# A change to a kernel

A Trainium2 kernel in raw Bass. Each change is traced through the code before it is run; then its result is given, and at the end why.

## The inputs

From the reference program:

~~~python
kernel_name = 'mk_adaln_d2_jaxref_r8_8f4403'
~~~

The reference program's inputs, by name, type and shape:

~~~text
L0_attn_x: float32 [2, 1024, 128]
L0_attn_w_qkv: float32 [384, 128]
L0_attn_w_proj: float32 [128, 128]
L0_attn_b_proj: float32 [128]
L0_attn_lambda_q1: float32 [4]
L0_attn_lambda_k1: float32 [4]
L0_attn_lambda_q2: float32 [4]
L0_attn_lambda_k2: float32 [4]
L0_attn_sub_norm_w: float32 [8]
L0_ffn_Wqkv: float32 [6, 128, 3072]
L0_ffn_q_scale: float32 [6, 64]
L0_ffn_k_scale: float32 [6, 64]
L0_ffn_Wo: float32 [6, 1024, 128]
L0_ffn_ln_g: float32 [6, 128]
L0_ffn_ln_b: float32 [6, 128]
L0_ffn_W1: float32 [6, 128, 682]
L0_ffn_b1: float32 [6, 682]
L0_ffn_W2: float32 [6, 341, 128]
L0_ffn_b2: float32 [6, 128]
L0_c: float32 [2, 128]
L0_wmod: float32 [128, 768]
L1_attn_Wq: float32 [128, 1024]
L1_attn_Wk: float32 [128, 1024]
L1_attn_Wv: float32 [128, 1024]
L1_attn_Wo: float32 [1024, 128]
L1_attn_bo: float32 [128]
L1_ffn_router_indices: int32 [256, 2]
L1_ffn_routing_weights: float32 [256, 8]
L1_ffn_gate_up_proj: float32 [8, 128, 256]
L1_ffn_gate_up_proj_bias: float32 [8, 256]
L1_ffn_down_proj: float32 [8, 128, 128]
L1_ffn_down_proj_bias: float32 [8, 128]
L1_c: float32 [2, 128]
L1_wmod: float32 [128, 768]
~~~

## The kernel

This version passes the check below. Parts that the changes do not touch are left out, as marked.

~~~python
from contextlib import ExitStack
import numpy as np
import concourse.bass as bass
from concourse import mybir
ALU = mybir.AluOpType
ACT = mybir.ActivationFunctionType
AX = mybir.AxisListType
F32 = mybir.dt.float32
BF16 = mybir.dt.bfloat16
I32 = mybir.dt.int32
ds = bass.ds
P = 128
# ... lines 13 to 18 left out
HEADS_B, DH, W = 16, 64, 32
INNER = HEADS_B * DH
# ... lines 21 to 48 left out
def rotary_constants():
    half = np.arange(0, DH, 2, dtype=np.float32)
    inv_freq = (1.0 / np.float32(10000.0) ** (half / np.float32(DH))).astype(np.float32)
# ... lines 52 to 54 left out
    base = ((half + np.float32(0.4 * DH)) / np.float32(1.4 * DH)).astype(np.float32)
# ... lines 56 to 59 left out
    sin[:, :DH // 2] *= -1
    inv = np.float32(1.0) / scale
    table = np.stack([cos * scale, sin * scale, cos * inv, sin * inv]).astype(np.float32)
    return np.ascontiguousarray(table.reshape(4, TILES_PER_BATCH, P, DH).transpose(2, 0, 1, 3))
# ... lines 64 to 66 left out
    before = np.where(k >= a, 0.0, -1e30)
# ... lines 68 to 74 left out
def layer_norm(nc, tag, res, src, dst, scale, shift, groups, width, eps, update=None, staggered=False):
    mean_mat, ident = res["mean_mat"], res["ident"]
    chunks = width // P
    with nc.cleanup_on_exit(), ExitStack() as ctx:
        def sb(name, shape, dt=F32):
            return ctx.enter_context(nc.sbuf_tensor(tag + name, shape, dt))
        def sem(name):
            return nc.alloc_semaphore(tag + name)
        centred = [sb(f"centred{i}", [P, width]) for i in range(2)]
        square = [sb(f"square{i}", [P, width]) for i in range(2)]
        sd = [sb(f"sd{i}", [P, chunks]) for i in range(2)]
        inv_sd = [sb(f"inv_sd{i}", [P, chunks]) for i in range(2)]
        normed = [sb(f"normed{i}", [P, width]) for i in range(2)]
# ... lines 88 to 102 left out
        def _(pe):
            for n, (at, batch) in enumerate(groups):
# ... lines 105 to 107 left out
                pe.matmul(ps_mean[n % 2][:, 0:width], mean_mat[:], src[:, at:at + width], start=True, stop=True).then_inc(mean_ready, 1)
# ... lines 109 to 131 left out
        def _(dve):
            for n, (at, batch) in enumerate(groups):
                if update is None:
                    dve.sem_inc(updated, 1)
                else:
                    other, gain = update
                    dve.scalar_tensor_tensor(out=src[:, at:at + width], in0=other[:, at:at + width], scalar=gain[:, batch:batch + 1],
                                             in1=src[:, at:at + width], op0=ALU.mult, op1=ALU.add).then_inc(updated, 1)
            def centre(n):
# ... lines 141 to 144 left out
                dve.tensor_tensor(centred[n % 2][:], src[:, at:at + width], ps_mean[n % 2][:, 0:width], ALU.subtract).then_inc(centred_ready, 1)
            centre(0)
            for n, (at, batch) in enumerate(groups):
# ... lines 148 to 154 left out
                dve.tensor_tensor(normed[n % 2][:], centred[n % 2][:], ps_spread[n % 2][:, 0:width], ALU.mult).then_inc(normed_ready, 1)
                dve.wait_ge(normed_ready, n + 1)
                if staggered:
                    dve.tensor_scalar(dst[0:64, at:at + width], normed[n % 2][0:64], scale[0:64, batch:batch + 1], shift[0:64, batch:batch + 1],
                                      ALU.mult, ALU.add)
                    dve.tensor_scalar(dst[64:P, at + 1:at + 1 + width], normed[n % 2][64:P], scale[64:P, batch:batch + 1], shift[64:P, batch:batch + 1],
                                      ALU.mult, ALU.add).then_inc(done, 1)
                else:
                    dve.tensor_scalar(dst[:, at:at + width], normed[n % 2][:], scale[:, batch:batch + 1], shift[:, batch:batch + 1],
                                      ALU.mult, ALU.add).then_inc(done, 1)
STATE_GROUPS = [(group_column(n), n // 2) for n in range(GROUPS)]
def load_and_modulate(nc, res, x_in, consts_in, c_in, wmod_in):
    x, ident, mod = res["x"], res["ident"], res["mod"]
    with nc.cleanup_on_exit(), ExitStack() as ctx:
        def sb(name, shape, dt=F32):
            return ctx.enter_context(nc.sbuf_tensor("p_" + name, shape, dt))
        def sem(name):
            return nc.alloc_semaphore("p_" + name)
# ... lines 173 to 238 left out
        def _(dve):
# ... lines 240 to 255 left out
            dve.tensor_scalar(mod[:, :, 1::3, :], raw[:, :, 1::3, :], 1.0, None, ALU.add).then_inc(steps, 1)
# ... lines 257 to 260 left out
            dve.scalar_tensor_tensor(out=mod[:, :, 2::3, :], in0=sign[:], scalar=-1.0, in1=size[:], op0=ALU.add, op1=ALU.mult).then_inc(steps, 1)
def project_maps(nc, res, h, ins):
    ident = res["ident"]
    terms_q, terms_k, v_aug = res["terms_q"], res["terms_k"], res["v_aug"]
    with nc.cleanup_on_exit(), ExitStack() as ctx:
        def sb(name, shape, dt=F32):
            return ctx.enter_context(nc.sbuf_tensor("q_" + name, shape, dt))
        def sem(name):
            return nc.alloc_semaphore("q_" + name)
# ... lines 270 to 298 left out
        def _(sp):
            sp.dma_start(w_rows[:, 0:3, :], ins["L0_attn_w_qkv"].rearrange("(a p) n -> p a n", p=P)).then_inc(loaded, 16)
            sp.dma_start(w_rows[:, 3, :], ins["L0_attn_w_proj"]).then_inc(loaded, 16)
            for i, name in enumerate(("q1", "k1", "q2", "k2")):
# ... lines 303 to 306 left out
            for i, (to, names) in enumerate(((terms_q, TERMS_Q), (terms_k, TERMS_K))):
# ... lines 308 to 311 left out
                for t, name in enumerate(names):
# ... lines 313 to 355 left out
        def _(dve):
# ... lines 357 to 370 left out
            dve.tensor_reduce(lam_sums[:], lam_products[:], AX.X, ALU.add).then_inc(lam_steps, 1)
# ... lines 372 to 374 left out
            dve.tensor_scalar(res["minus_lam"][:], res["minus_lam"][:], -LAMBDA_INIT, None, ALU.add).then_inc(lam_steps, 1)
# ... lines 376 to 378 left out
def join_maps(nc, res):
    x, joined, head_mean, ident = res["x"], res["joined"], res["head_mean"], res["ident"]
    with nc.cleanup_on_exit(), ExitStack() as ctx:
        def sb(name, shape, dt=F32):
            return ctx.enter_context(nc.sbuf_tensor("j_" + name, shape, dt))
        def sem(name):
            return nc.alloc_semaphore("j_" + name)
# ... lines 386 to 426 left out
        def _(dve):
# ... lines 428 to 432 left out
            def join(n):
# ... lines 434 to 439 left out
                dve.scalar_tensor_tensor(out=diff[n % 2][:], in0=mean[n % 2][:, 1], scalar=res["minus_lam"][:, 0:1], in1=mean[n % 2][:, 0],
                                         op0=ALU.mult, op1=ALU.add).then_inc(diff_ready, 1)
# ... lines 442 to 454 left out
            def update(n):
                at = group_column(n)
                dve.wait_ge(gated_ready, n + 1)
                dve.tensor_tensor(x[:, at:at + GROUP], x[:, at:at + GROUP], gated[n % 2][:], ALU.add).then_inc(x_ready, 1)
# ... lines 459 to 537 left out
def attention_maps(nc, res):
    terms_q, terms_k, v_aug, joined, ident = res["terms_q"], res["terms_k"], res["v_aug"], res["joined"], res["ident"]
    ident_b = res["ident_b"]
    with nc.cleanup_on_exit(), ExitStack() as ctx:
# ... lines 542 to 545 left out
        def sem(name):
            return nc.alloc_semaphore("a_" + name)
# ... lines 548 to 680 left out
        def _(pe):
# ... lines 682 to 706 left out
            def weigh(w):
# ... lines 708 to 714 left out
                for place, (side, half) in enumerate(((1, 0), (1, 1), (0, 0), (0, 1))):
# ... lines 716 to 749 left out
        def _(dve):
            for u in range(UNITS * PAIRS_A):
# ... lines 752 to 755 left out
                dve.tensor_reduce(minus_max[p % 2][:, side, 0, qt:qt + 1], ps_max[u % 2][:], AX.X, ALU.max, negate=True).then_inc(max_taken, 1)
def exp_of(n):
    return 2 * (n // 3) + (n % 3 == 2)
def local_blocks(nc, res, wts):
    y, z, ident, ident_b, mean_mat = res["y"], res["z"], res["ident"], res["ident_b"], res["mean_mat"]
    rope_base, band, inner_tile = res["rope_base"], res["band"], res["inner_tile"]
    PAIRS = HEADS_B // 2
    with nc.cleanup_on_exit(), ExitStack() as ctx:
        def sb(name, shape, dt=F32):
            return ctx.enter_context(nc.sbuf_tensor("b_" + name, shape, dt))
        def pb(name, shape, dt=F32):
            return ctx.enter_context(nc.psum_tensor("b_" + name, shape, dt))
        def sem(name):
            return nc.alloc_semaphore("b_" + name)
        w_qkv = sb("w_qkv", [P, 2 * 3 * INNER])
        w_o = sb("w_o", [P, PAIRS, D])
        w_1 = sb("w_1", [P, 2 * MLP])
        w_2 = sb("w_2", [P, 3, D])
        bias_1 = sb("bias_1", [P, 6])
        vecs = sb("vecs", [P, 3])
        head_scale = sb("head_scale", [P, 4, DH])
        rope = sb("rope", [P, 2 * 4 * TILES_PER_BATCH, DH])
        xs = [sb(f"xs{i}", [P, P]) for i in range(2)]
        square_q = sb("square_q", [P, INNER])
        square_k = sb("square_k", [P, INNER])
        rot_q = sb("rot_q", [P, HEADS_B, DH])
        rot_k = sb("rot_k", [P, HEADS_B, DH])
        turned_q = sb("turned_q", [P, HEADS_B, DH])
        turned_k = sb("turned_k", [P, HEADS_B, DH])
        norm2 = sb("norm2", [P, 2 * HEADS_B])
        unused = sb("unused", [P, 1])
        norm = sb("norm", [P, 2 * HEADS_B])
        floored = sb("floored", [P, 2 * HEADS_B])
        inv_norm = sb("inv_norm", [P, 2 * HEADS_B])
        qT = sb("qT", [P, PAIRS, P])
        kT = [sb(f"kT{i}", [P, PAIRS, 2, W + P]) for i in range(2)]
        v = [sb(f"v{i}", [P, INNER]) for i in range(2)]
        v_edge = [sb(f"v_edge{i}", [P, INNER]) for i in range(2)]
        probs = sb("probs", [P, HEADS_B, 2, W])
        row_max = sb("row_max", [P, HEADS_B])
        row_sum = sb("row_sum", [P, HEADS_B])
        inv_sum = sb("inv_sum", [P, HEADS_B])
        packed = sb("packed", [P, HEADS_B, W])
        packed_own = sb("packed_own", [P, HEADS_B, W])
        probsT = sb("probsT", [P, P // W, HEADS_B, W])
        edgeT = sb("edgeT", [P, HEADS_B, W])
        outT = sb("outT", [P, PAIRS, P])
        centred = sb("centred", [P, GROUP])
        square_z = sb("square_z", [P, GROUP])
        sd = sb("sd", [P, GROUP // P])
        inv_sd = sb("inv_sd", [P, GROUP // P])
        scaled = sb("scaled", [P, GROUP])
        xn = sb("xn", [P, 2, GROUP])
        gelu = sb("gelu", [P, 3, GROUP])
        gated = sb("gated", [P, 3, GROUP])
        psQ = pb("psQ", [P, INNER])
        psK = pb("psK", [P, INNER])
        psS = pb("psS", [P, INNER])
        psD = [pb(f"psD{i}", [P, 512]) for i in range(2)]
        ps_gate = [psQ[:, 0:512], psQ[:, 512:1024], psK[:, 0:512]]
        ps_up = [psK[:, 512:1024], psS[:, 0:512], psS[:, 512:1024]]
        ps_norm = [psS[:, 512:1024], psD[1][:]]
        ps_y = [psD[0][:], psK[:, 0:512]]
        zeroed = sem("zeroed")
        w_qkv_in = sem("w_qkv_in")
        w_o_in = sem("w_o_in")
        scales_in = sem("scales_in")
        w_mlp_in = sem("w_mlp_in")
        rope_ready = sem("rope_ready")
        xs_ready = sem("xs_ready")
        q_ready = sem("q_ready")
        k_ready = sem("k_ready")
        v_half = sem("v_half")
        v_held = sem("v_held")
# ... lines 830 to 835 stand in the diff
        inv_norm_ready = sem("inv_norm_ready")
        parts_q_ready = sem("parts_q_ready")
        parts_k_ready = sem("parts_k_ready")
        sum_q_ready = sem("sum_q_ready")
        sum_k_ready = sem("sum_k_ready")
        unit_q_ready = sem("unit_q_ready")
        unit_k_ready = sem("unit_k_ready")
        qT_half = sem("qT_half")
        kT_half = sem("kT_half")
        qT_held = sem("qT_held")
        kT_held = sem("kT_held")
        kT_old = sem("kT_old")
        scores_ready = sem("scores_ready")
        max_ready = sem("max_ready")
        shifted_ready = sem("shifted_ready")
        exp_ready = sem("exp_ready")
        sum_ready = sem("sum_ready")
        inv_sum_ready = sem("inv_sum_ready")
        probs_ready = sem("probs_ready")
        packed_ready = sem("packed_ready")
        packed_own_ready = sem("packed_own_ready")
        back_placed = sem("back_placed")
        own_placed = sem("own_placed")
        out_half = sem("out_half")
        outT_held = sem("outT_held")
        wo_ready = sem("wo_ready")
        z_ready = sem("z_ready")
        mean_ready = sem("mean_ready")
        centred_ready = sem("centred_ready")
        square_z_ready = sem("square_z_ready")
        var_ready = sem("var_ready")
        sd_ready = sem("sd_ready")
        inv_sd_ready = sem("inv_sd_ready")
        spread_ready = sem("spread_ready")
        scaled_ready = sem("scaled_ready")
        xn_ready = sem("xn_ready")
        gate_ready = sem("gate_ready")
        up_ready = sem("up_ready")
        gelu_ready = sem("gelu_ready")
        gated_ready = sem("gated_ready")
        mlp_ready = sem("mlp_ready")
        y_ready = sem("y_ready")
        T8 = TILES_PER_BATCH
        LAST = DEPTH - 1
        TABLES = 4 * T8
        def tile_at(b, s, lag):
            return (b * T8 + s - lag) % TILES if isinstance(s, int) else b * T8 + s - lag
        def column(t):
            return t * P + t // T8 + 1
        def first_half(l, b):
            return isinstance(l, int) and l == 0 and b == 0
        def stream(eng, step, middle=None, mlp=None):
            def half(l, b, first=False):
                step(l, b, 0, 0, (0,) if first else (0, 1, 2))
                at = l * TILES + b * T8
                if first:
                    step(l, b, 1, 1, (0, 1))
                else:
                    step(l, b, 1, 1, (0, 1, 2), (l - 1 + b, 1 - b, at))
                if middle:
                    middle(l, b)
                if mlp and not first:
                    mlp(l - 1 + b, 1 - b, at + 2, at)
                with eng.Fori(1, T8 // 2) as turn:
                    step(l, b, 2 * turn, 0, (0, 1, 2))
                    step(l, b, 2 * turn + 1, 1, (0, 1, 2))
            half(0, 0, True)
            half(0, 1)
            with eng.Fori(1, LAST) as l:
                half(l, 0)
                half(l, 1)
# ... lines 907 to 914 left out
        def _(sp):
# ... lines 916 to 923 left out
            def load_scales(l):
                for i, name in ((0, "q_scale"), (2, "k_scale")):
                    row = wts[name][ds(l, 1)]
                    sp.dma_start(head_scale[:, i, :], row.to_broadcast([P, DH])).then_inc(scales_in, 16)
                    sp.dma_start(head_scale[:, i + 1, 0:DH // 2], row[:, DH // 2:DH].to_broadcast([P, DH // 2])).then_inc(scales_in, 16)
                    sp.dma_start(head_scale[:, i + 1, DH // 2:DH], row[:, 0:DH // 2].to_broadcast([P, DH // 2])).then_inc(scales_in, 16)
            def load_mlp(l):
                sp.dma_start(w_1[:], wts["W1"][ds(l, 1)].rearrange("o p n -> p (o n)")).then_inc(w_mlp_in, 16)
                w2 = wts["W2"][ds(l, 1)].rearrange("o m n -> (o m) n")
                for c, (lo, size) in enumerate(CHUNKS):
                    sp.dma_start(w_2[0:size, c, :], w2[lo:lo + size, :]).then_inc(w_mlp_in, 16)
                for half in range(2):
                    b1 = wts["b1"][ds(l, 1)].rearrange("o n -> (o n)")
                    for c, (lo, size) in enumerate(CHUNKS):
                        sp.dma_start(bias_1[0:size, 3 * half + c:3 * half + c + 1],
                                     b1[half * MLP + lo:half * MLP + lo + size].rearrange("(p o) -> p o", o=1)).then_inc(w_mlp_in, 16)
                for i, name in enumerate(("ln_g", "ln_b", "b2")):
# ... lines 941 to 948 left out
                    if 2 in lags:
                        sp.wait_ge(out_half, 2 * (T - 1))
                    sp.dma_start(edgeT[P - W:P], packed[0:W]).then_inc(back_placed, 16)
                    for j in range(1, P // W):
                        sp.dma_start(probsT[W * j - W:W * j, j], packed[W * j:W * j + W]).then_inc(back_placed, 16)
                    sp.wait_ge(packed_own_ready, T)
                    for j in range(P // W):
                        sp.dma_start(probsT[W * j:W * j + W, j], packed_own[W * j:W * j + W]).then_inc(own_placed, 16)
                if b == 0 and not isinstance(s, int) and not (isinstance(l, int) and l == LAST):
                    load_qkv_part(l + 1, (l + 1) % 2, s - 2)
            def middle(l, b):
                if b == 1:
                    return
                start = isinstance(l, int) and l == 0
                if not start:
                    sp.wait_ge(wo_ready, TILES * l)
                    load_o(l)
                    sp.wait_ge(y_ready, GROUPS * l)
                    load_mlp(l)
                else:
                    sp.wait_ge(rope_ready, 4)
                if not (isinstance(l, int) and l == LAST):
                    load_scales(l + 1)
            load_qkv(0, 0)
            load_scales(0)
            load_o(0)
            load_mlp(0)
            sp.wait_ge(zeroed, 9)
            stream(sp, step, middle)
        @block.gpsimd
        def _(pool):
            pool.memset(kT[0][:], 0.0).then_inc(zeroed, 1)
            pool.memset(kT[1][:], 0.0).then_inc(zeroed, 1)
            pool.memset(v[1][:], 0.0).then_inc(zeroed, 1)
            pool.memset(probsT[:], 0.0).then_inc(zeroed, 1)
            pool.memset(edgeT[:], 0.0).then_inc(zeroed, 1)
            for i in range(2):
                pool.memset(v_edge[i][:], 0.0).then_inc(zeroed, 1)
            pool.wait_ge(zeroed, 7)
            for b in range(BATCHES):
                pool.memset(y[64:P, column(b * T8):column(b * T8) + 1], 0.0).then_inc(zeroed, 1)
            pool.wait_ge(zeroed, 9)
            def tokens_of(t, par):
                pool.tensor_copy(xs[par][:], y[:, ds(column(t), P)]).then_inc(xs_ready, 1)
            def tables(l):
                pool.wait_ge(scales_in, 16 * 6 * (l + 1))
                for i in range(4):
                    pool.tensor_tensor(rope[:, ds(l % 2 * TABLES + i * T8, T8), :], rope_base[:, i],
                                       head_scale[:, i:i + 1, :].to_broadcast([P, T8, DH]), ALU.mult).then_inc(rope_ready, 1)
            def middle(l, b):
                if b == 1 and not (isinstance(l, int) and l == LAST):
                    tables(l + 1)
            def step(l, b, s, par, lags, ahead=None):
                T = l * TILES + b * T8 + s
                def add(rot, turned, parts, added):
                    pool.wait_ge(parts, 2 * T + 2)
                    pool.tensor_tensor(turned[:], rot[:], turned[:], ALU.add).then_inc(added, 1)
                def unit(rot, turned, added, ready, used, lo):
                    pool.wait_ge(added, T + 1)
                    pool.wait_ge(inv_norm_ready, T + 1)
                    pool.wait_ge(used, 2 * T)
                    pool.tensor_tensor(rot[:], turned[:], inv_norm[:, lo:lo + HEADS_B].unsqueeze(2).to_broadcast([P, HEADS_B, DH]),
                                       ALU.mult).then_inc(ready, 1)
                if 2 in lags:
                    if 0 in lags:
                        after_tables = b == 1 and not isinstance(s, int) and not (isinstance(l, int) and l == LAST)
                        pool.wait_ge(rope_ready, 4 * (l + 2) if after_tables else 4 * (l + 1))
                if 0 in lags:
                    if 1 in lags:
                        pool.wait_ge(v_half, 2 * T)
                    if not isinstance(s, int):
# ... lines 1020 to 1025 stand in the diff
                if 1 in lags:
                    pool.wait_ge(inv_sum_ready, T)
                    for c in range(2):
                        pool.tensor_tensor(probs[:, :, c, :], probs[:, :, c, :],
                                           inv_sum[:].unsqueeze(2).to_broadcast([P, HEADS_B, W]), ALU.mult).then_inc(probs_ready, 1)
                if 0 in lags:
                    pool.wait_ge(sum_k_ready, T + 1)
                    for half in range(2):
                        heads = slice(8 * half, 8 * half + 8)
                        pool.wait_ge(inv_norm_ready, T + 1)
                        pool.wait_ge(kT_half, 2 * T)
                        pool.tensor_tensor(rot_k[:, heads], turned_k[:, heads],
                                           inv_norm[:, HEADS_B + 8 * half:HEADS_B + 8 * half + 8].unsqueeze(2).to_broadcast([P, 8, DH]),
                                           ALU.mult).then_inc(unit_k_ready, 1)
            tokens_of(0, 0)
            tables(0)
            stream(pool, step, middle)
        @block.scalar
        def _(act):
            act.wait_ge(zeroed, 9)
            def norm_start(l, b, n):
                G = l * GROUPS + 2 * b + n
                act.wait_ge(centred_ready, G + 1)
                act.wait_ge(var_ready, G)
                act.activation(square_z[:], centred[:], ACT.Square).then_inc(square_z_ready, 1)
            def norm_end(l, b, n):
                G = l * GROUPS + 2 * b + n
                act.wait_ge(var_ready, G + 1)
                act.activation(sd[:], ps_norm[n][:, 0:4], ACT.Sqrt, bias=res["eps"][:, 0:1]).then_inc(sd_ready, 1)
                act.wait_ge(scaled_ready, G + 1)
                act.activation(xn[:, n, :], scaled[:], ACT.Identity, bias=vecs[:, 1:2]).then_inc(xn_ready, 1)
            def step(l, b, s, par, lags, ahead=None):
                T = l * TILES + b * T8 + s
                if 1 in lags:
                    act.wait_ge(scores_ready, T - 1)
                    act.wait_ge(kT_held, 4 * (T - 1))
                    act.activation(kT[1 - par][:, :, :, 0:W].rearrange("p a s k -> p (a s) k"),
                                   kT[par][:, :, :, P:P + W].rearrange("p a s k -> p (a s) k"),
                                   ACT.Copy, scale=inner_tile[:, ds(tile_at(b, s, 1), 1)]).then_inc(kT_old, 1)
                    for half in range(2):
                        act.wait_ge(qT_half, 2 * (T - 1) + half + 1)
                        act.activation(qT[:, 4 * half:4 * half + 4, :].rearrange("p a b -> p (a b)"), psD[half][:], ACT.Copy).then_inc(qT_held, 1)
                if 0 in lags:
                    act.wait_ge(q_ready, T + 1)
                    act.wait_ge(norm2_ready, 2 * T)
                    act.activation(square_q[:], psQ[:], ACT.Square).then_inc(square_q_ready, 1)
                    act.wait_ge(k_ready, T + 1)
                    act.activation(square_k[:], psK[:], ACT.Square).then_inc(square_k_ready, 1)
                if 1 in lags:
                    for half in range(2):
                        act.wait_ge(kT_half, 2 * (T - 1) + half + 1)
                        for side in range(2):
                            rows = slice(64 * side, 64 * side + 64)
                            act.activation(kT[1 - par][rows, 4 * half:4 * half + 4, side, W:W + P],
                                           psD[half][rows, :].rearrange("p (a b) -> p a b", b=P), ACT.Copy).then_inc(kT_held, 1)
                if 0 in lags:
                    act.wait_ge(norm2_ready, 2 * T + 2)
                    act.wait_ge(floored_ready, T)
                    act.activation(norm[:], norm2[:], ACT.Sqrt).then_inc(norm_ready, 1)
                def out_copy(half):
                    act.wait_ge(wo_ready, T - 2)
                    act.wait_ge(out_half, 2 * (T - 2) + half + 1)
                    act.activation(outT[:, 4 * half:4 * half + 4, :].rearrange("p a b -> p (a b)"), psD[half][:], ACT.Copy).then_inc(outT_held, 1)
                if 1 in lags:
                    act.activation(unused[:], res["eps"][:, 0:1], ACT.Exp)
                if 2 in lags:
                    out_copy(0)
                    out_copy(1)
                if 1 in lags:
                    act.wait_ge(shifted_ready, T)
                    act.activation(probs[:], probs[:], ACT.Exp, scale=QK_SCALE).then_inc(exp_ready, 1)
                if ahead:
# ... lines 1098 to 1108 left out
            def mlp(l, b, begun, ended):
                for n in range(2):
                    G = l * GROUPS + 2 * b + n
                    act.wait_ge(gated_ready, 3 * G)
                    for c, (lo, size) in enumerate(CHUNKS):
# ... lines 1114 to 1120 left out
        def _(pe):
# ... lines 1122 to 1138 left out
            def step(l, b, s, par, lags, ahead=None):
# ... lines 1140 to 1143 left out
                def turn(src, unit, parts, held, done):
                    for half in range(2):
                        pe.wait_ge(unit, parts * (T - 1) + half % parts + 1)
# ... lines 1147 to 1152 left out
                def project(ps, ready, used, squared, lo):
                    pe.wait_ge(used, 2 * T)
                    pe.wait_ge(squared, T)
                    for half in range(2):
                        last_mm = pe.matmul(ps[:, 512 * half:512 * half + 512], xs[par][:],
                                            w_qkv[:, ds(w_at + lo + 512 * half, 512)], start=True, stop=True)
                    last_mm.then_inc(ready, 1)
                if 1 in lags:
# ... lines 1161 to 1163 left out
                    turn(rot_q, unit_q_ready, 1, None, qT_half)
                if 0 in lags:
                    pe.wait_ge(xs_ready, T + 1)
                    project(psQ, q_ready, parts_q_ready, square_q_ready, 0)
                    if 2 in lags:
                        pe.wait_ge(y_ready, GROUPS * l + 2 * b - (2 if isinstance(s, int) else 0))
                    project(psK, k_ready, parts_k_ready, square_k_ready, INNER)
                if 1 in lags:
                    turn(rot_k, unit_k_ready, 2, qT_held, kT_half)
# ... lines 1173 to 1189 left out
                if 2 in lags:
# ... lines 1191 to 1198 left out
                    for half in range(2):
                        for pair in range(4 * half, 4 * half + 4):
                            for side in range(2):
# ... lines 1202 to 1204 left out
                                pe.matmul(psD[half][rows, at:at + P].rearrange("p (j w) -> p j w", w=W), v[par][:, DH * head:DH * head + DH], probsT[:, :, head, :],
                                          start=(pair % 4 == 0), stop=False, skip_group_check=True)
                        for pair in range(4 * half, 4 * half + 4):
                            for side in range(2):
# ... lines 1209 to 1211 left out
                                last_mm = pe.matmul(psD[half][rows, at:at + W], v_edge[par][:, DH * head:DH * head + DH], edgeT[:, head, :],
# ... lines 1213 to 1222 left out
                            pe.wait_ge(outT_held, 2 * (T - 2) + half + 1)
                        elif 1 in lags:
                            pe.wait_ge(kT_held, 4 * T)
                        pe.matmul(psD[half][:], xs[par][:], w_qkv[:, ds(w_at + 2 * INNER + 512 * half, 512)],
                                  start=True, stop=True).then_inc(v_half, 1)
                if ahead:
                    variance(ahead[0], ahead[1], 0)
                if 2 in lags:
                    if not isinstance(s, int):
                        pe.wait_ge(w_o_in, 16 * (l + 1))
                    pe.wait_ge(outT_held, 2 * (T - 1))
                    if 1 in lags:
                        pe.wait_ge(shifted_ready, T)
                    else:
                        pe.wait_ge(z_ready, T - 2)
                    for pair in range(PAIRS):
                        last_mm = pe.matmul(psS[:, 0:P], w_o[:, pair, :], outT[:, pair, :], start=(pair == 0), stop=(pair == PAIRS - 1))
                    last_mm.then_inc(wo_ready, 1)
                if ahead:
                    spread(ahead[0], ahead[1], 0)
            def mlp(l, b, begun, ended):
                pe.wait_ge(w_mlp_in, 16 * 13 * (l + 1))
                pe.wait_ge(z_ready, ended)
                pe.wait_ge(outT_held, 2 * ended)
                pe.wait_ge(v_held, 2 * begun)
                pe.wait_ge(square_q_ready, begun)
                pe.wait_ge(square_k_ready, begun)
                pe.wait_ge(parts_q_ready, 2 * begun)
                pe.wait_ge(parts_k_ready, 2 * begun)
                for n in range(2):
                    G = l * GROUPS + 2 * b + n
                    pe.wait_ge(xn_ready, G + 1)
                    for c, (lo, size) in enumerate(CHUNKS):
                        if n > 0:
                            pe.wait_ge(gelu_ready, 3 * (G - 1) + c + 1)
                        pe.matmul(ps_gate[c][0:size, :], w_1[:, MLP + lo:MLP + lo + size], xn[:, n, :], start=True, stop=True).then_inc(gate_ready, 1)
                    if n == 0:
                        mean(l, b, 1, ended)
                    for c, (lo, size) in enumerate(CHUNKS):
                        if c == 2 and n == 0:
                            variance(l, b, 1)
                        if n > 0:
                            pe.wait_ge(gated_ready, 3 * (G - 1) + c + 1)
                        pe.matmul(ps_up[c][0:size, :], w_1[:, lo:lo + size], xn[:, n, :], start=True, stop=True).then_inc(up_ready, 1)
                    if n > 0:
                        pe.wait_ge(gelu_ready, 3 * G + 3)
                    for c, (lo, size) in enumerate(CHUNKS):
                        pe.wait_ge(gated_ready, 3 * G + c + 1)
                        last_mm = pe.matmul(ps_y[n], w_2[0:size, c, :], gated[0:size, c, :], start=(c == 0), stop=(c == 2))
                        if c == 0 and n == 0:
                            spread(l, b, 1)
                    last_mm.then_inc(mlp_ready, 1)
            stream(pe, step, None, mlp)
        @block.vector
        def _(dve):
            dve.wait_ge(zeroed, 9)
            def centre(l, b, n):
                G = l * GROUPS + 2 * b + n
                at = group_column(2 * b + n)
                dve.wait_ge(mean_ready, G + 1)
                dve.wait_ge(scaled_ready, G)
                dve.wait_ge(square_z_ready, G)
                dve.tensor_tensor(centred[:], z[:, at:at + GROUP], ps_norm[n], ALU.subtract).then_inc(centred_ready, 1)
            def invert(l, b, n):
                G = l * GROUPS + 2 * b + n
                dve.wait_ge(sd_ready, G + 1)
                dve.wait_ge(spread_ready, G)
                dve.reciprocal(inv_sd[:], sd[:]).then_inc(inv_sd_ready, 1)
            def scale(l, b, n):
                G = l * GROUPS + 2 * b + n
                dve.wait_ge(spread_ready, G + 1)
                dve.wait_ge(xn_ready, G)
                dve.scalar_tensor_tensor(out=scaled[:], in0=centred[:], scalar=vecs[:, 0:1], in1=ps_norm[n], op0=ALU.mult, op1=ALU.mult).then_inc(scaled_ready, 1)
            def step(l, b, s, par, lags, ahead=None):
                T = l * TILES + b * T8 + s
                def rotary_cos(ps, rot, parts, halfT, tab):
                    dve.wait_ge(halfT, 2 * T)
                    dve.tensor_tensor(rot[:], ps[:].rearrange("p (h d) -> p h d", d=DH),
                                      rope[:, ds(l % 2 * TABLES + tab * T8 + s, 1), :].to_broadcast([P, HEADS_B, DH]), ALU.mult).then_inc(parts, 1)
                def rotary_sin(ps, turned, parts, tab):
                    swapped = ps[:].rearrange("p (h s d) -> p h s d", s=2, d=DH // 2)[:, :, ::-1, :]
                    table = rope[:, ds(l % 2 * TABLES + (tab + 1) * T8 + s, 1), :].to_broadcast([P, HEADS_B, DH]).rearrange("p h (s d) -> p h s d", s=2)
                    dve.tensor_tensor(turned[:].rearrange("p h (s d) -> p h s d", s=2), swapped, table, ALU.mult).then_inc(parts, 1)
                def squared_norm(squares, squared, lo):
                    dve.wait_ge(squared, T + 1)
                    dve.tensor_reduce(norm2[:, lo:lo + HEADS_B], squares[:].rearrange("p (h d) -> p h d", d=DH), AX.X, ALU.add).then_inc(norm2_ready, 1)
# ... lines 1309 to 1318 stand in the diff
                    scores = psS[:].rearrange("p (h k) -> p h k", k=2 * W)
                    dve.tensor_reduce(row_max[:], scores, AX.X, ALU.max).then_inc(max_ready, 1)
                if 1 in lags:
                    dve.wait_ge(max_ready, T)
                    if 2 in lags:
                        dve.wait_ge(packed_own_ready, T - 1)
                    rows = probs[:].rearrange("p h c k -> p h (c k)")
                    dve.tensor_tensor(rows, scores, row_max[:].unsqueeze(2).to_broadcast([P, HEADS_B, 2 * W]), ALU.subtract).then_inc(shifted_ready, 1)
                if 0 in lags:
                    dve.wait_ge(norm_ready, T + 1)
                    dve.tensor_scalar(floored[:], norm[:], NORM_FLOOR, None, ALU.max).then_inc(floored_ready, 1)
                    dve.wait_ge(floored_ready, T + 1)
                    dve.wait_ge(unit_k_ready, 2 * T)
                    dve.reciprocal(inv_norm[:], floored[:]).then_inc(inv_norm_ready, 1)
                    rotary_cos(psK, rot_k, parts_k_ready, kT_half, 2)
                if ahead:
                    dve.wait_ge(w_mlp_in, 16 * 13 * (ahead[0] + 1))
                    centre(ahead[0], ahead[1], 0)
                if 1 in lags:
                    dve.wait_ge(exp_ready, T)
                    dve.tensor_reduce(row_sum[:], rows, AX.X, ALU.add).then_inc(sum_ready, 1)
                    dve.wait_ge(sum_ready, T)
                    if 2 in lags:
                        dve.wait_ge(probs_ready, 2 * (T - 1))
                    dve.reciprocal(inv_sum[:], row_sum[:]).then_inc(inv_sum_ready, 1)
                if 0 in lags:
                    rotary_sin(psK, turned_k, parts_k_ready, 2)
                    dve.wait_ge(parts_k_ready, 2 * T + 2)
                    dve.tensor_tensor(turned_k[:], rot_k[:], turned_k[:], ALU.add).then_inc(sum_k_ready, 1)
                def add_projection():
                    dve.wait_ge(wo_ready, T - 1)
                    at = column(tile_at(b, s, 2))
                    dve.tensor_tensor(z[0:64, ds(at, P)], y[0:64, ds(at, P)], psS[0:64, 0:P], ALU.add)
                    dve.tensor_tensor(z[64:P, ds(at + 1, P)], y[64:P, ds(at + 1, P)], psS[64:P, 0:P], ALU.add).then_inc(z_ready, 1)
                if ahead:
                    add_projection()
                    invert(ahead[0], ahead[1], 0)
                if 1 in lags:
                    dve.wait_ge(probs_ready, 2 * T - 1)
                    if 2 in lags:
                        dve.wait_ge(back_placed, 64 * (T - 1))
                    dve.transpose(packed[:], probs[:, :, 0, :]).then_inc(packed_ready, 1)
                    if 2 in lags and not ahead:
                        add_projection()
                    dve.wait_ge(probs_ready, 2 * T)
                    if 2 in lags:
                        dve.wait_ge(own_placed, 64 * (T - 1))
                    dve.transpose(packed_own[:], probs[:, :, 1, :]).then_inc(packed_own_ready, 1)
                    if ahead:
                        scale(ahead[0], ahead[1], 0)
                elif ahead:
                    scale(ahead[0], ahead[1], 0)
                elif 2 in lags:
                    add_projection()
            def mlp(l, b, begun, ended):
                for n in range(2):
                    G = l * GROUPS + 2 * b + n
                    if n == 0:
                        centre(l, b, 1)
                    dve.wait_ge(mlp_ready, G)
                    for c, (lo, size) in enumerate(CHUNKS):
                        dve.wait_ge(up_ready, 3 * G + c + 1)
                        dve.wait_ge(gelu_ready, 3 * G + c + 1)
                        dve.scalar_tensor_tensor(out=gated[0:size, c, :], in0=ps_up[c][0:size, :], scalar=bias_1[0:size, c:c + 1],
                                                 in1=gelu[0:size, c, :], op0=ALU.add, op1=ALU.mult).then_inc(gated_ready, 1)
                    if n == 0:
                        invert(l, b, 1)
                        scale(l, b, 1)
                    dve.wait_ge(mlp_ready, G + 1)
                    at = group_column(2 * b + n)
                    to = at if isinstance(l, int) and l == LAST else at + 1
                    dve.scalar_tensor_tensor(out=y[0:64, at:at + GROUP], in0=ps_y[n][0:64], scalar=vecs[0:64, 2:3], in1=z[0:64, at:at + GROUP],
                                             op0=ALU.add, op1=ALU.add)
                    dve.scalar_tensor_tensor(out=y[64:P, to:to + GROUP], in0=ps_y[n][64:P], scalar=vecs[64:P, 2:3], in1=z[64:P, at + 1:at + 1 + GROUP],
                                             op0=ALU.add, op1=ALU.add).then_inc(y_ready, 1)
            stream(dve, step, None, mlp)
def linear_attention(nc, res, h, wts, before):
    x, ident, causal, mod = res["x"], res["ident"], res["causal"], res["mod"]
    PAIRS = HEADS_C // 2
    AUG = DH + 1
    with nc.cleanup_on_exit(), ExitStack() as ctx:
        def sb(name, shape, dt=F32):
            return ctx.enter_context(nc.sbuf_tensor("c_" + name, shape, dt))
        def pb(name, shape, dt=F32):
            return ctx.enter_context(nc.psum_tensor("c_" + name, shape, dt))
        def sem(name):
            return nc.alloc_semaphore("c_" + name)
        w_q = sb("w_q", [P, INNER])
        w_k = sb("w_k", [P, INNER])
# ... lines 1408 to 1418 left out
        attn = [sb(f"attn{i}", [P, HEADS_C, DH]) for i in range(2)]
# ... lines 1420 to 1424 left out
        with nc.Block() as loads:
            @loads.sync
            def _(sp):
                for i, (to, name) in enumerate(((w_q, "L1_attn_Wq"), (w_k, "L1_attn_Wk"), (w_v, "L1_attn_Wv"))):
# ... lines 1429 to 1472 left out
        def _(pool):
# ... lines 1474 to 1477 left out
            def step(eng, turn, par, lags, steady):
                g = 2 * turn + par
                if 2 in lags:
                    eng.wait_ge(gated_ready, g - 1)
                    at = column(turn - 1, par)
                    eng.tensor_tensor(x[:, ds(at, P)], x[:, ds(at, P)], gated[:], ALU.add).then_inc(x_ready, 1)
            peeled(step)(pool)
        @block.tensor
        def _(pe):
            def step(eng, turn, par, lags, steady):
                g = 2 * turn + par
                prev = 1 - par
                for j in range(4):
                    if 1 in lags:
# ... lines 1492 to 1496 left out
                        for i in range(4):
                            pair, side = 2 * j + i // 2, i % 2
                            rows = slice(DH * side, DH * side + DH)
# ... lines 1500 to 1542 left out
                if 1 in lags:
# ... lines 1544 to 1546 left out
                    for half in range(2):
                        eng.wait_ge(attn_ready, 4 * (g - 1) + 3 + half)
                        for head in range(8):
                            pair, side = divmod(head, 2)
                            lo = DH * (8 * half + head)
                            last_mm = eng.matmul(ps_out[half][DH * side:DH * side + DH, AUG * pair:AUG * pair + AUG],
                                                 k[prev][:, lo:lo + DH], v[prev][:, 8 * half + head, :], start=True, stop=True)
# ... lines 1554 to 1563 left out
        def _(act):
            act.wait_ge(ones_set, 2)
            def step(eng, turn, par, lags, steady):
                g = 2 * turn + par
                for j in range(4):
                    if 0 in lags and j == 3:
                        if steady:
                            eng.wait_ge(state_ready, 2 * (g - 1))
                        for half in range(2):
                            eng.wait_ge(proj_ready, 8 * g + 7 + half)
                            eng.activation(v[par][:, 8 * half:8 * half + 8, 0:DH], ps_proj[half][:].rearrange("p (h e) -> p h e", e=DH), ACT.Copy).then_inc(v_held, 1)
# ... lines 1575 to 1585 left out
        def _(dve):
# ... lines 1587 to 1589 left out
            def normalise(eng, T, j, par):
                eng.wait_ge(out_ready, 4 * T + j + 1)
                sums = ps_out[j % 2][:, 0:4 * AUG].rearrange("p (h e) -> p h e", e=AUG)
                eng.reciprocal(inv[j % 2][:], sums[:, :, DH]).then_inc(inv_ready, 1)
                eng.wait_ge(inv_ready, 4 * T + j + 1)
                eng.tensor_tensor(attn[par][:, 4 * j:4 * j + 4, :], sums[:, :, 0:DH],
                                  inv[j % 2][:].unsqueeze(2).to_broadcast([P, 4, DH]), ALU.mult).then_inc(attn_ready, 1)
            def step(eng, turn, par, lags, steady):
# ... lines 1598 to 1604 left out
                for j in range(4):
# ... lines 1606 to 1615 left out
                    if 0 in lags and j < 3:
# ... lines 1617 to 1622 left out
                        for half in range(2):
                            eng.wait_ge(proj_ready, 8 * g + 2 * j + half + 1)
                            cols = slice(4 * half, 4 * half + 4)
                            if j == 0:
                                eng.tensor_scalar(qT[par][:, cols, :].rearrange("p a b -> p (a b)"), ps_proj[half][:], 0.0, FLOOR_C, ALU.max, ALU.add).then_inc(q_held, 1)
                            elif j == 1:
                                eng.tensor_scalar(kT[par][:, cols, :].rearrange("p a b -> p (a b)"), ps_proj[half][:], 0.0, FLOOR_C, ALU.max, ALU.add).then_inc(kT_held, 1)
                            else:
                                eng.tensor_scalar(k[par][:, 512 * half:512 * half + 512], ps_proj[half][:], 0.0, FLOOR_C, ALU.max, ALU.add).then_inc(k_held, 1)
                if 1 in lags:
                    normalise(eng, T, 3, prev)
                    for half in range(2):
                        eng.wait_ge(state_ready, 2 * T + half + 1)
                        for side in range(2):
                            rows = slice(DH * side, DH * side + DH)
                            to = state[prev][rows, 4 * half:4 * half + 4, side, :]
                            eng.tensor_tensor(to, to, ps_out[half][rows, 0:4 * AUG].rearrange("p (a e) -> p a e", e=AUG), ALU.add).then_inc(state_added, 1)
            peeled(step)(dve)
def experts(nc, res, h, wts, before):
# ... lines 1642 to 1644 left out
    with nc.cleanup_on_exit(), ExitStack() as ctx:
# ... lines 1646 to 1649 left out
        def sem(name):
            return nc.alloc_semaphore("d_" + name)
# ... lines 1652 to 1757 left out
        def _(dve):
# ... lines 1759 to 1769 left out
            dve.tensor_tensor(weight[:], picked[:, :, 0, :], picked[:, :, 1, :], ALU.add).then_inc(router_steps, 3)
# ... lines 1771 to 1773 left out
            for e in range(EXPERTS):
# ... lines 1775 to 1778 left out
                dve.tensor_scalar(gate[s][:], ps_gate[s][:], bias[:, 0, e:e + 1], LIMIT, ALU.add, ALU.min).then_inc(gate_held, 1)
                dve.wait_ge(up_ready, e + 1)
                dve.tensor_scalar(up[s][:], ps_up[s][:], bias[:, 1, e:e + 1], LIMIT, ALU.add, ALU.min).then_inc(up_held, 1)
# ... lines 1782 to 1787 left out
                dve.tensor_scalar(up1[s][:], up[s][:], -LIMIT, 1.0, ALU.max, ALU.add).then_inc(up1_ready, 1)
# ... lines 1789 to 1793 left out
            dve.scalar_tensor_tensor(out=x[:, tokens], in0=ps_out[:], scalar=res["mod"][:, 1, 5, 0:1], in1=x[:, tokens],
                                     op0=ALU.mult, op1=ALU.add).then_inc(x_ready, 1)
def store(nc, res, out):
    x, ident = res["x"], res["ident"]
    with nc.cleanup_on_exit(), ExitStack() as ctx:
        rows = [ctx.enter_context(nc.sbuf_tensor(f"o_rows{n}", [P, 4, D], F32)) for n in range(GROUPS)]
        ps_rows = [ctx.enter_context(nc.psum_tensor(f"o_ps_rows{n}", [P, 4, D], F32)) for n in range(GROUPS)]
        turned = nc.alloc_semaphore("o_turned")
# ... lines 1802 to 1823 left out
def build(nc, ins, consts, out):
    terms_q = nc.dram_tensor("terms_q", [MAPS, HD_A * TERMS, N], BF16).ap()
    terms_k = nc.dram_tensor("terms_k", [MAPS, HD_A * TERMS, N], BF16).ap()
    with ExitStack() as ctx:
        def sb(name, shape, dt=F32):
            return ctx.enter_context(nc.sbuf_tensor(name, shape, dt))
        res = {
# ... lines 1831 to 1835 left out
            "rope_base": sb("rope_base", [P, 4, TILES_PER_BATCH, DH]), "band": sb("band", [P, TILES, 2 * W], BF16),
# ... lines 1837 to 1893 left out
~~~

## The check

Each version is built for the chip and then run in the instruction-level simulator with its race detector on. The run must end, and the outputs must be finite and agree with the reference within bounds. A version can fail by a data race, a semaphore race, a deadlock, NaN or inf, wrong values, a read of memory that it has not written, or a refusal by the build. The simulator fills memory that was never written with NaN and refuses most reads of bytes that still belong to an earlier tile. The race detector takes semaphore waits and drains, with what follows from them, as order. Queue order serves between TensorE's matmuls and transposes, except in the row-tile case below; on another engine it does not order a compute instruction's write after an earlier compute instruction's read, whatever the distance. It also counts as data races, when nothing orders them, two engines on one PSUM bank and 32-partition quadrant, reads included; two matmuls from different row tiles of one tiling mode into one bank and quadrant; and two Pool instructions in which different Q7 cores both read or both write the same 16 partitions, the cores being counted from each operand's start partition. A wait on an engine's compute instruction covers its earlier compute instructions. Most reads of SBUF or PSUM bytes last written under another tensor's name are refused, padding included.

## Change 1, to the kernel above

~~~diff
--- before.py
+++ after.py
@@ -830,6 +830,7 @@
         v_edge_in = sem("v_edge_in")
         square_q_ready = sem("square_q_ready")
         square_k_ready = sem("square_k_ready")
+        square_q_folded = sem("square_q_folded")
         norm2_ready = sem("norm2_ready")
         norm_ready = sem("norm_ready")
         floored_ready = sem("floored_ready")
@@ -1020,6 +1021,11 @@
                         pool.wait_ge(y_ready, GROUPS * l + 2 * b)
                     elif 2 in lags:
                         pool.wait_ge(y_ready, GROUPS * l + 2 * b - 2)
+                    squares = square_q[:].rearrange("p (h d) -> p h d", d=DH)
+                    pool.wait_ge(square_q_ready, T + 1)
+                    for n, width in enumerate((32, 16)):
+                        pool.tensor_tensor(squares[:, :, 0:width], squares[:, :, 0:width], squares[:, :, width:2 * width], ALU.add).then_inc(square_q_folded, 1)
+                        pool.wait_ge(square_q_folded, 2 * T + n + 1)
                     add(rot_q, turned_q, parts_q_ready, sum_q_ready)
                     tokens_of((b * T8 + s + 1) % TILES, 1 - par)
                     unit(rot_q, turned_q, sum_q_ready, unit_q_ready, qT_half, 0)
@@ -1309,10 +1315,12 @@
                 if isinstance(s, int) and s == 0 and b == 0 and 0 in lags:
                     dve.wait_ge(rope_ready, 4 * (l + 1))
                 if 0 in lags:
-                    dve.wait_ge(norm_ready, T)
-                    squared_norm(square_q, square_q_ready, 0)
+                    dve.wait_ge(square_q_ready, T + 1)
                     rotary_cos(psQ, rot_q, parts_q_ready, qT_half, 0)
                     rotary_sin(psQ, turned_q, parts_q_ready, 0)
+                    dve.wait_ge(norm_ready, T)
+                    dve.wait_ge(square_q_folded, 2 * T + 2)
+                    dve.tensor_reduce(norm2[:, 0:HEADS_B], square_q[:].rearrange("p (h d) -> p h d", d=DH)[:, :, 0:16], AX.X, ALU.add).then_inc(norm2_ready, 1)
                     squared_norm(square_k, square_k_ready, HEADS_B)
                 if 1 in lags:
                     dve.wait_ge(scores_ready, T)
~~~

### Trace

1. The diff, in order.
 - One semaphore, `square_q_folded`, is added.
 - Pool, under `0 in lags`, waits on `square_q_ready`, folds `square_q` in place at widths 32 and 16, and increments and waits on `square_q_folded`, all before `add`.
 - DVE waits on `square_q_ready`, runs both q rotary products first, then waits on `norm_ready` and `square_q_folded`, and reduces columns 0:16 of each head into `norm2[:, 0:HEADS_B]`. The squared-norm call for q is gone; the one for k stays.

2. Arithmetic. `square_q` is [P, 1024], viewed as 16 heads by 64. Width 32 leaves pair sums in 0:32; width 16 adds 16:32 into 0:16. Reducing 16 columns then sums all 64 squares. All operands are fp32 in SBUF, start at partition 0 and have shapes [P,16,32] or [P,16,16]. Pool may not touch PSUM, and none is touched. The output coincides exactly with in0, and in1 is disjoint. Values differ only in rounding order.

3. Do the two folds race? The second reads columns 0:32 that the first wrote. Pool order is not sufficient, but `pool.wait_ge(square_q_folded, 2 * T + n + 1)` lies between them. At T=0 the waits are 1 and 2; at T=1, 3 and 4; at T=17, 35 and 36. Each step with lag 0 adds two, and T counts those steps across batches and layers, so the last of K steps ends at 2K. Only Pool increments this semaphore. The cores also keep identical partition shares, since every operand starts at 0. Closed by that wait.

4. Who writes `square_q` before the fold? ACT does, by `act.activation(square_q[:], psQ[:], ACT.Square).then_inc(square_q_ready, 1)`; Pool waits for T + 1. DVE's read waits for `2 * T + 2`, after both folds. Can ACT overwrite early at T+1? Its guard is `act.wait_ge(norm2_ready, 2 * T)`, there 2T+2: both DVE reductions of step T are done, and the q one followed Pool's folds. So the next write is ordered after Pool's reads and writes and DVE's read.

5. Has moving `norm_ready` exposed anything? It protects `norm2` from ACT's Sqrt of step T-1, and it still precedes both reductions. The rotary products write `rot_q` and `turned_q`. `rotary_cos` waits `qT_half` at 2T, which PE gives after `unit_q_ready` reached T, so Pool's reading of `turned_q` and PE's reading of `rot_q` are finished. The sine product follows that wait.

6. Does DVE now read `psQ` while ACT reads it? The Trainium skill's PSUM page counts read against read on one bank and quadrant as a collision. The removed q call held the wait that kept them apart; `dve.wait_ge(square_q_ready, T + 1)` replaces it ahead of `rotary_cos`. PE's next write waits for `parts_q_ready` 2T and `square_q_ready` T, and its MLP use waits for the corresponding `begun` counts. No gap opens.

7. Can Pool's fold wait close a cycle? Pool's `add` already waited for `parts_q_ready` 2T+2, whose DVE products followed `square_q_ready` T+1. The fold wait is therefore met before one that Pool already had. The genuinely new edge is DVE's reduction waiting for Pool in the same step.

8. That edge at T=0: `tokens_of(0, 0)` precedes the stream; PE projects, ACT squares to 1, Pool folds to 2, DVE reduces. At a middle T=5, Pool must finish step 4: its k unit needs `sum_k_ready` 5, `inv_norm_ready` 5 and `kT_half` 8, all from step-4 or earlier work. Its probability products need `inv_sum_ready` 4, from DVE step 4. `v_half` 10 comes from PE's step 4, ahead of the q projection of step 5. None needs DVE's step-5 reduction.

9. Half boundaries. At step 1 of (1,0), Pool's `y_ready` threshold is 4-2=2, met by an earlier half. In the dynamic steps it is 4, supplied by DVE's MLP just before them. Pool's `tables` needs scales that SP requested in the b=0 middle, behind `wo_ready` and `y_ready` counts of earlier work. ACT's and PE's MLP printed waits include none on Pool's next step. The last lag-0 step has the same pattern; the drain steps skip the fold. Parts of the drain and of PE are left out, so nothing is rested on them.

10. Semaphore meanings elsewhere: `norm2_ready` still rises by two per step, both on DVE, and ACT waits for the pair. `parts_q_ready` still rises by two. Thus neither the Sqrt nor `add` can start on a partial result.

11. No fault is established. The riskiest new access is Pool's in-place write to `square_q`, between ACT's write and DVE's read; `pool.wait_ge(square_q_ready, T + 1)`, `dve.wait_ge(square_q_folded, 2 * T + 2)` and ACT's `norm2_ready` wait close it on both sides. The forecast is a pass, with a small remainder for the omitted lines.

Verdict before the run: it passes the check (chance of passing: 91 in 100).

### Result

The version passed the check. It also gave the right result on a Trainium2 chip.

## Why change 1 passed

A near version failed with a data race:

~~~text
PsumBankConflict: PSUM bank conflict (core 0): DVE READ(b_psQ) and the earlier Activation READ(b_psQ) both use PSUM bank 0, partitions 0-31, and nothing orders them: the earlier instruction is Activation instruction #808 and engine DVE is only synchronized with Activation instructions through #807.
Prior Instruction I-12765 : ACT Activation wait:S[b_norm2_ready]>=0 out=[dt.float32@b_square_q_set:[[1024, 128], [1, 1024]]] in=[dt.float32@b_psQ_set:[[1024, 128], [1, 1024]], 0, 1, 0] func=ActivationFunctionType.Square  update:S[b_square_q_ready]++1
[cut]
~~~

From that version to this one:

~~~diff
--- before.py
+++ after.py
@@ -1302,6 +1302,5 @@
             def step(l, b, s, par, lags, ahead=None):
                 T = l * TILES + b * T8 + s
-                def rotary_cos(ps, rot, projected, parts, halfT, tab):
-                    dve.wait_ge(projected, T + 1)
+                def rotary_cos(ps, rot, parts, halfT, tab):
                     dve.wait_ge(halfT, 2 * T)
                     dve.tensor_tensor(rot[:], ps[:].rearrange("p (h d) -> p h d", d=DH),
@@ -1317,5 +1316,6 @@
                     dve.wait_ge(rope_ready, 4 * (l + 1))
                 if 0 in lags:
-                    rotary_cos(psQ, rot_q, q_ready, parts_q_ready, qT_half, 0)
+                    dve.wait_ge(square_q_ready, T + 1)
+                    rotary_cos(psQ, rot_q, parts_q_ready, qT_half, 0)
                     rotary_sin(psQ, turned_q, parts_q_ready, 0)
                     dve.wait_ge(norm_ready, T)
@@ -1339,5 +1339,5 @@
                     dve.wait_ge(unit_k_ready, 2 * T)
                     dve.reciprocal(inv_norm[:], floored[:]).then_inc(inv_norm_ready, 1)
-                    rotary_cos(psK, rot_k, k_ready, parts_k_ready, kT_half, 2)
+                    rotary_cos(psK, rot_k, parts_k_ready, kT_half, 2)
                 if ahead:
                     dve.wait_ge(w_mlp_in, 16 * 13 * (ahead[0] + 1))
~~~

The easiest place to break is bank sharing on `psQ`, because the change moves DVE's rotary products ahead of the q reduction. Formerly `squared_norm(square_q, square_q_ready, 0)` held DVE until ACT's Square had finished with `psQ`. That call is gone, and `dve.wait_ge(square_q_ready, T + 1)` now stands before `rotary_cos` and keeps the two reads apart.

The near version shows what that wait prevents. There `rotary_cos` waited on `q_ready`, which says PE has written `psQ`, and on `qT_half`, which PE gives before that projection; ACT's Square starts on the same `q_ready` count. The message names a DVE read of `b_psQ` against Activation instruction #808, the Square I-12765, in bank 0, partitions 0-31, with DVE synchronized only through #807. The DVE instruction is cut; it is likely the cosine product, the first `psQ` reader. The printed wait `S[b_norm2_ready]>=0` fits T = 0.

The deciding rule, in the check and the message, is that two engines in one PSUM bank and quadrant need an order, reads included. The Trainium skill's PSUM page reports the same for ScalarE and VectorE reads on trn2. The near version's chip behaviour is not run.

The in-place folds also hold: `pool.wait_ge(square_q_folded, 2 * T + n + 1)` separates them, DVE waits for `2 * T + 2`, and ACT's next Square waits for both reductions.

The trace in hindsight. The forecast was right. Step 6 decided it: it saw that the removed call carried the `psQ` separation and named the wait that replaces it. Steps 3 and 4 closed the folds; their counts recompute, 35 and 36 at T = 17 included. The pass settles step 8's deadlock question for this program.

Step 9 is false at l = 0: "behind `wo_ready` and `y_ready` counts of earlier work". In that `middle`, SP instead takes `sp.wait_ge(rope_ready, 4)`, which `tables(0)` meets before the stream, so the conclusion survives. Step 9 also marks drain and PE lines as left out. Its `y_ready` numbers 2 and 4 assume GROUPS is 4, whose definition is not printed.

To carry over. When a reduction is moved behind PSUM reads on the same engine, check whether its wait also kept another engine's reads off that bank. A wait on the matmul that filled the bank does not order two readers.
